# A change to a kernel

A Trainium2 kernel in raw Bass. Each change is traced through the code before it is run; then its result is given, and at the end why.

## The inputs

From the reference program:

~~~python
kernel_name = 'mk_recurrent_d2_jaxref_r4_f5de78'
~~~

The reference program's inputs, by name, type and shape:

~~~text
L0_attn_x: float32 [8, 512, 256]
L0_attn_w_qkv: float32 [768, 256]
L0_attn_w_swiglu: float32 [512, 256]
L0_attn_w_out: float32 [256, 256]
L0_ffn_router_w1: float32 [256, 128]
L0_ffn_router_w2: float32 [128, 16]
L0_ffn_w1: float32 [16, 256, 512]
L0_ffn_w2: float32 [16, 256, 512]
L0_ffn_w3: float32 [16, 512, 256]
L1_attn_ln_scale: float32 [256]
L1_attn_ln_bias: float32 [256]
L1_attn_wq: float32 [256, 256]
L1_attn_wk: float32 [256, 256]
L1_attn_wv: float32 [256, 256]
L1_ffn_Wr: float32 [256, 8]
L1_ffn_rb: float32 [8]
L1_ffn_W1: float32 [8, 256, 512]
L1_ffn_W2: float32 [8, 512, 256]
L1_ffn_W3: float32 [8, 256, 512]
L1_ffn_Ws1: float32 [256, 512]
L1_ffn_Ws2: float32 [512, 256]
L1_ffn_Ws3: float32 [256, 512]
~~~

## The kernel

This version passes the check below. Parts that the changes do not touch are left out, as marked.

~~~python
import numpy as np
import concourse.bass as bass
from concourse import mybir
from contextlib import ExitStack
F32 = mybir.dt.float32
F32R = mybir.dt.float32r
I32 = mybir.dt.int32
U32 = mybir.dt.uint32
ALU = mybir.AluOpType
ACT = mybir.ActivationFunctionType
AX = mybir.AxisListType
P = 128
NB, S, D = 8, 512, 256
NTOK = NB * S
T = S // P
DC = D // P
NT = NTOK // P
RH = 128
E0, FF, CAP = 16, 512, 64
FC = FF // P
E1, TOP = 8, 2
# ... lines 22 to 24 left out
NH, HD = 16, 16
QH = 4
NQ = NH // QH
ROW = D + 2
LN_EPS, LN1_EPS, RMS_EPS, CUM_EPS = 1e-5, 1e-6, 1.1920929e-07, 1e-6
# ... lines 30 to 37 left out
def land(eng, k):
    eng.sem_inc(k.made, 1)
class Steps:
    def __init__(self, eng, sem, per_turn, turn):
        self.eng, self.sem, self.per_turn, self.base, self.n = eng, sem, per_turn, turn * per_turn, 0
    def step(self, ins):
        ins.then_inc(self.sem, 1)
        self.n += 1
    def wait(self, back=0):
        self.eng.wait_ge(self.sem, self.base + (self.n - back))
    def end(self):
        assert self.n == self.per_turn, (self.n, self.per_turn)
# ... lines 50 to 52 left out
    def sb(self, name, shape, dt=F32):
        return self.ctx.enter_context(self.nc.sbuf_tensor(self.tag + name, list(shape), dt))
# ... lines 55 to 63 left out
def normalise_stats(nc, own, k, x, stats, mean_var):
# ... lines 65 to 67 left out
    own.wait()
# ... lines 69 to 71 left out
def layer0_norm(nc, R, k, m, x_b, xn_b, w):
    sb, sem = R.sb, R.sem
# ... lines 74 to 77 left out
    hT = sb("hT", [P, 2, S])
    B = R.banks(8)
    r_in, x_in, xn_out = sem("r_in"), [sem(f"x_in{u}") for u in range(2)], [sem(f"xn_out{u}") for u in range(2)]
    stats_done, veps_done, rstd_done, xn_done = [sem(n) for n in ("stats_done", "veps_done", "rstd_done", "xn_done")]
    xT_ps, xT_sb, h_ps, h_sb, lg_ps, lg_sb, r_done, half_set = [sem(n) for n in ("xT_ps", "xT_sb", "h_ps", "h_sb", "lg_ps", "lg_sb", "r_done", "half_set")]
    with nc.Block() as block:
        @block.sync
        def _(sp):
# ... lines 86 to 92 left out
            sp.dma_start(rw2[:, P - E0:P], w["rw2"]).then_inc(r_in, 16)
# ... lines 94 to 106 left out
        def _(pe):
# ... lines 108 to 116 left out
            def hidden(n):
                pe.wait_ge(xT_sb, n + 1)
                if n >= 2:
                    pe.wait_ge(h_sb, n - 1)
# ... lines 121 to 123 left out
            def logits(n):
                pe.wait_ge(h_sb, n + 1)
                first = (NB - 1 - n) * E0
                nc.tensor.matmul(B[6][:], rw2[:, first:first + P], hT[:, n % 2, :], start=n == 0, stop=n == NB - 1).then_inc(lg_ps, 1)
# ... lines 128 to 137 left out
        def _(act):
            for n in range(NB):
                act.wait_ge(xT_ps, n + 1)
                for ch in range(DC):
                    ins = nc.scalar.activation(m.xnT[:, n, ch, :], B[2 * (n % 2) + ch][:], ACT.Copy)
                ins.then_inc(xT_sb, 1)
# ... lines 144 to 150 stand in the diff
        @block.gpsimd
        def _(pool):
            flat_rstd = rstd[:].rearrange("p b t -> p (b t)")
            flat_var = mv[:, :, :, 1].rearrange("p b t -> p (b t)")
            first = Steps(pool, half_set, 2, 0)
            first.step(nc.gpsimd.memset(m.half[:], -0.5))
            first.step(nc.gpsimd.memset(rw2[:], 0.0))
            first.wait()
            first.end()
            for n in range(NB):
# ... lines 161 to 166 left out
                own.wait()
                own.step(nc.gpsimd.tensor_tensor(small[:, 1, now], small[:, 0, now], flat_var[:, now], ALU.mult))
                own.wait()
                land(pool, k)
                own.step(nc.gpsimd.tensor_scalar(small[:, 2, now], small[:, 1, now], RMS_EPS, None, ALU.add))
                own.wait()
                own.step(nc.gpsimd.tensor_tensor(m.r2[:, now], small[:, 2, now], m.half[:, now], ALU.pow))
                own.wait()
                own.step(nc.gpsimd.tensor_tensor(m.r2sq[:, now], m.r2[:, now], m.r2[:, now], ALU.mult))
                own.step(nc.gpsimd.tensor_scalar(m.r2neg[:, now], m.r2[:, now], -1.0, None, ALU.mult))
                own.wait()
                own.end()
        @block.vector
        def _(dve):
            def statistics(n):
# ... lines 182 to 191 left out
                nc.vector.tensor_scalar(veps[:, n, :], mv[:, n, :, 1], LN_EPS, None, ALU.add).then_inc(veps_done, 1)
# ... lines 193 to 205 left out
def layer0_mix_and_experts(nc, R, k, m, xn_rows, xn_b, f_rows, f_b, xs_g, none_rows, wsw_d, w1_d, w2_d, w3_d):
    sb, sem = R.sb, R.sem
    ST = NB * CAP // P
    BE = NB * E0
# ... lines 210 to 216 stand in the diff
    sg, guT = sb("sg", [P, S]), sb("guT", [P, DC, S])
    raw = [sb(f"raw{i}", s) for i, s in enumerate(([P, DC, FF], [P, DC, FF], [P, FC, D]))]
    w1, w2 = [[[sb(f"{n}{u}{part}", [P, DC, FF], F32R) for part in ("hi", "lo")] for u in range(2)] for n in ("w1", "w2")]
    w3 = [sb("w3" + part, [P, FC, D], F32R) for part in ("hi", "lo")]
    xeT, heT = [[sb(n + part, s, F32R) for part in ("hi", "lo")] for n, s in (("xeT", [P, DC, S]), ("heT", [P, FC, S]))]
    h, sge, ye = sb("h", [P, 2, S]), sb("sge", [P, 2, S]), sb("ye", [P, ST, D])
    xg = [sb(f"xg{u}", [P, ST, D]) for u in range(2)]
    B = R.banks(8)
    GATE, VALUE, YE, QK, V, MIX = B[0], B[1], B[2:4], B[4], B[5], B[6:8]
    filled, xres_in = sem("filled"), sem("xres_in")
    qkv_ps, qkv_sb, ssq_done, scale_done, small_done = [sem(n) for n in ("qkv_ps", "qkv_sb", "ssq_done", "scale_done", "small_done")]
    exp_done, kv_done, sums_done, cum_ps = [sem(n) for n in ("exp_done", "kv_done", "sums_done", "cum_ps")]
    den_steps, y_done, yT_ps, yT_hi, yT_lo = [sem(n) for n in ("den_steps", "y_done", "yT_ps", "yT_hi", "yT_lo")]
    uv_ps, sg_done, gu_done, out_ps, s0_done = [sem(n) for n in ("uv_ps", "sg_done", "gu_done", "out_ps", "s0_done")]
# ... lines 231 to 236 left out
    neg_max, total, inv = sb("neg_max", [P, 1]), sb("total", [P, 1]), sb("inv", [P, 1])
    best, place = sb("best", [P, CAP]), sb("place", [P, CAP], U32)
    row0, row0f = sb("row0", [P, 1], I32), sb("row0f", [P, 1])
    rows, share = sb("rows", [P, 2, CAP]), sb("share", [P, 2, CAP])
    wsum, wsum2, winv = sb("wsum", [P, 1]), sb("wsum2", [P, 1]), sb("winv", [P, 1])
# ... lines 242 to 260 stand in the diff
            def load(i, e):
                if e:
                    sp.wait_ge(w_lo, 3 * (e - 1) + i + 1)
                elif i == 2:
# ... lines 265 to 289 left out
        def _(pe):
            def qkv_(n, t):
                pe.wait_ge(qkv_sb, T * n + t)
                for bank, f0, f1 in ((QK, 0, 2 * D), (V, 2 * D, 3 * D)):
                    for ch in range(DC):
# ... lines 295 to 312 stand in the diff
                    for t in range(T):
                        ins = nc.tensor.transpose(MIX[ch][:, t * P:(t + 1) * P], y[:, t, ch * P:(ch + 1) * P], k.ident[:])
                ins.then_inc(yT_ps, 1)
            def gates(n, j):
# ... lines 317 to 319 left out
                for bank, f in ((MIX[0], DC + j), (MIX[1], j)):
                    ins = product3(nc, bank[:], wsw, yT, [((slice(None), ch, slice(f * P, (f + 1) * P)), (slice(None), ch)) for ch in range(DC)])
# ... lines 322 to 336 left out
            def up(e, f):
# ... lines 338 to 344 left out
            def down(e, i):
# ... lines 346 to 355 left out
            pe.wait_ge(m.w_in, 2 * 16)
            for t in range(T):
                qkv_(0, t)
# ... lines 359 to 374 stand in the diff
                    gates(a, i)
                elif kind == "out":
                    out_(a)
                elif kind == "up":
# ... lines 379 to 384 stand in the diff
        def _(act):
            def squared(n, t):
                act.wait_ge(qkv_sb, T * n + t + 1)
                if t == 0:
                    act.wait_ge(scale_done, n)
                for i in range(2):
                    act.wait_ge(ssq_done, 2 * (T * n + t))
# ... lines 392 to 399 stand in the diff
                for t in range(T):
                    nc.scalar.activation(qkv[:, t, 0:D], qkv[:, t, 0:D], ACT.Exp, scale=scale[:, t, 0:1]).then_inc(exp_done, 1)
            def copy_y(n):
                act.wait_ge(yT_ps, n + 1)
                act.wait_ge(uv_ps, DC * n)
                for ch in range(DC):
                    nc.scalar.activation(yT[0][:, ch, :], MIX[ch][:], ACT.Copy).then_inc(yT_hi, 1)
            def gate(n, j):
                act.wait_ge(uv_ps, DC * n + j + 1)
                act.wait_ge(gu_done, DC * n + j)
                nc.scalar.activation(sg[:], MIX[0][:], ACT.Silu).then_inc(sg_done, 1)
# ... lines 411 to 418 left out
            def high_x(e):
                act.wait_ge(xT_ps, e + 1)
                act.wait_ge(up_ps, FC * e)
                for c, bank in enumerate((GATE, VALUE)):
                    nc.scalar.activation(xeT[0][:, c, :], bank[:], ACT.Copy).then_inc(x_hi, 1)
            def expert_gate(e, f):
                act.wait_ge(up_ps, FC * e + f + 1)
                act.wait_ge(h_done, max(FC * e + f - 1, 0))
                nc.scalar.activation(sge[:, f % 2, :], GATE[:], ACT.Silu).then_inc(sge_done, 1)
# ... lines 428 to 440 left out
            nc.scalar.activation(ex, k.logits[:], ACT.Exp, bias=neg_max[:], accum_out=total[:]).then_inc(choice_exp, 1)
            act.wait_ge(raw_in[2], 16)
            nc.scalar.activation(wsw[0][:], wsw_raw, ACT.Copy).then_inc(yT_hi, 1)
            squared(0, 0)
            for i in range(3):
# ... lines 446 to 454 stand in the diff
                elif kind == "turn":
                    copy_y(a)
                elif kind == "gates":
                    gate(a, i)
                elif kind == "up":
                    if i == 1 and a:
                        high_w(2, a)
                    if i >= 2 and a + 1 < E0:
# ... lines 463 to 471 stand in the diff
        @block.gpsimd
        def _(pool):
            def factors(n):
                own = Steps(pool, small_done, 6, n)
# ... lines 476 to 478 left out
                own.step(nc.gpsimd.tensor_scalar(s[0], ssq[:].rearrange("p t i -> p (t i)"), 1.0 / D, None, ALU.mult))
                own.wait()
                for i in range(2):
                    own.step(nc.gpsimd.tensor_tensor(s[1].rearrange("p (t i) -> p t i", i=2)[:, :, i], s[0].rearrange("p (t i) -> p t i", i=2)[:, :, i],
                                                     m.r2sq[:, n * T:(n + 1) * T], ALU.mult))
                own.wait()
                land(pool, k)
                own.step(nc.gpsimd.tensor_scalar(s[2], s[1], RMS_EPS, None, ALU.add))
                own.wait()
                own.step(nc.gpsimd.tensor_tensor(s[3], s[2], m.half[:, 0:2 * T], ALU.pow))
                own.wait()
                pool.wait_ge(exp_done, 2 * T * n)
                z = s[3].rearrange("p (t i) -> p t i", i=2)
                own.step(nc.gpsimd.tensor_tensor(scale[:, :, 0], z[:, :, 0], m.r2neg[:, n * T:(n + 1) * T], ALU.mult))
# ... lines 493 to 504 stand in the diff
                    pool.wait_ge(xT_ps, e - 1)
                land(pool, k)
                for t in range(ST):
                    nc.gpsimd.indirect_dma_start(xg[u][:, t, :], None, xn_rows, bass.IndirectOffsetOnAxis(k.slot_row[:, e, t:t + 1], 0)).then_inc(xg_in[u], 16)
            def combine(e):
# ... lines 510 to 512 left out
                for t in range(ST):
                    nc.gpsimd.indirect_dma_start(f_rows, bass.IndirectOffsetOnAxis(k.slot_row[:, e, t:t + 1], 0), ye[:, t, :], None,
                                                 compute_op=ALU.add).then_inc(f_out, 16)
            def low_w(i):
                pool.wait_ge(w_hi, i + 1)
                dst = (w1[0], w2[0], w3)[i]
                nc.gpsimd.tensor_tensor(dst[1][:], raw[i][:], dst[0][:].bitcast(F32), ALU.subtract).then_inc(w_lo, 1)
            pool.wait_ge(yT_hi, 1)
            nc.gpsimd.tensor_tensor(wsw[1][:], wsw_raw, wsw[0][:].bitcast(F32), ALU.subtract).then_inc(wsw_lo, 1)
            for i in range(3):
                low_w(i)
# ... lines 524 to 537 stand in the diff
                        if a + 1 < E0:
                            fetch(a + 1)
            combine(E0 - 1)
            pool.wait_ge(f_out, 16 * ST * E0)
        @block.vector
        def _(dve):
            def copy_qkv(n, t):
                dve.wait_ge(qkv_ps, T * n + t + 1)
# ... lines 546 to 576 stand in the diff
                    dve.wait_ge(yT_hi, 1 + DC * n + ch + 1)
                    nc.vector.tensor_tensor(yT[1][:, ch, :], MIX[ch][:], yT[0][:, ch, :].bitcast(F32), ALU.subtract).then_inc(yT_lo, 1)
            def gated(n, j):
# ... lines 580 to 582 left out
                nc.vector.tensor_tensor(guT[:, j, :], MIX[1][:], sg[:], ALU.mult).then_inc(gu_done, 1)
            def residual(n):
# ... lines 585 to 589 left out
                ins.then_inc(s0_done, 1)
            def low_w(i, e):
                dst = (w1[e % 2], w2[e % 2], w3)[i]
                dve.wait_ge(w_hi, 3 * e + i + 1)
                nc.vector.tensor_tensor(dst[1][:], raw[i][:], dst[0][:].bitcast(F32), ALU.subtract).then_inc(w_lo, 1)
            def low_x(e):
                for c, bank in enumerate((GATE, VALUE)):
                    dve.wait_ge(x_hi, DC * e + c + 1)
                    ins = nc.vector.tensor_tensor(xeT[1][:, c, :], bank[:], xeT[0][:, c, :].bitcast(F32), ALU.subtract)
                ins.then_inc(x_lo, 1)
            def hidden(e, f):
                dve.wait_ge(sge_done, FC * e + f + 1)
                dve.wait_ge(h_lo, max(FC * e + f - 1, 0))
                nc.vector.tensor_tensor(h[:, f % 2, :], VALUE[:], sge[:, f % 2, :], ALU.mult).then_inc(h_done, 1)
            def low_h(e, f):
# ... lines 605 to 611 stand in the diff
            dve.wait_ge(choice_exp, 1)
            own.step(nc.vector.reciprocal(inv[:], total[:]))
            own.wait()
            own.step(nc.vector.tensor_scalar(prob[0], ex, inv[:], None, ALU.mult))
            own.wait()
            for r in range(CAP // 8):
                eight, src, dst = best[:, 8 * r:8 * r + 8], prob[r % 2], prob[(r + 1) % 2]
                own.step(nc.vector.max(eight, src))
                own.wait()
                own.step(nc.vector.max_index(place[:, 8 * r:8 * r + 8], eight, src))
                own.step(nc.vector.match_replace(dst, eight, src, -1.0))
                own.wait()
# ... lines 624 to 626 left out
            own.wait()
            own.step(nc.vector.tensor_scalar(wsum2[:], wsum[:], 1e-9, None, ALU.add))
            own.wait()
            own.step(nc.vector.reciprocal(winv[:], wsum2[:]))
            own.wait()
            own.step(nc.vector.tensor_scalar(share[:, 0, :], best[:], winv[:], None, ALU.mult))
            own.step(nc.vector.tensor_scalar(share[:, 1, :], best[:], winv[:], None, ALU.mult))
            own.step(nc.vector.tensor_scalar(rows[:, 0, :], place[:], row0f[:], None, ALU.add))
            own.wait()
            own.end()
            nc.vector.tensor_scalar(rows[:, 1, :], place[:], row0f[:], None, ALU.add).then_inc(choice_done, 1)
            dve.wait_ge(choice_ps, 1)
            for par in range(2):
                half = slice(par * CAP, (par + 1) * CAP)
                for dst, bank in ((k.slot_row, YE[0]), (k.slot_share, YE[1])):
# ... lines 642 to 657 stand in the diff
                    gated(a, i)
                elif kind == "out":
                    residual(a)
                elif kind == "up":
                    hidden(a, i)
                    if i == 1 and a:
                        low_w(2, a)
# ... lines 665 to 674 stand in the diff
    wq, wk, wv, wr = sb("wq", [P, DC, D]), sb("wk", [P, DC, D]), sb("wv", [P, DC, D]), sb("wr", [P, DC, E1])
    lnw, lnb, lnw_row, lnb_row = sb("lnw", [P, DC]), sb("lnb", [P, DC]), sb("lnw_row", [P, D]), sb("lnb_row", [P, D])
    x, f0, g, x1, xn, xa = [[sb(f"{n}{u}", [P, T, D]) for u in range(2)] for n in ("x", "f0", "g", "x1", "xn", "xa")]
# ... lines 678 to 680 left out
    xnT, xaT = [[sb(f"{n}{u}", [P, DC, S]) for u in range(2)] for n in ("xnT", "xaT")]
    hi, lo = sb("hi", [P, 2 * DC, S], F32R), sb("lo", [P, 2 * DC, S], F32R)
    v = [sb(f"v{u}", [P, T, NH, 2 * HD]) for u in range(2)]
    B = R.banks(8)
# ... lines 685 to 691 left out
    def flat(ap):
# ... lines 693 to 695 left out
    with nc.Block() as block:
# ... lines 697 to 736 left out
        def _(pe):
# ... lines 738 to 749 left out
            def project(n, i):
                bank = ring(n, i)
# ... lines 752 to 755 left out
            def logits(n):
                bank = ring(n, 2 * DC)
# ... lines 758 to 784 left out
        def _(act):
            def gate(n):
# ... lines 787 to 789 left out
                nc.scalar.activation(g[n % 2][:], f0[n % 2][:], ACT.Silu).then_inc(g_done, 1)
# ... lines 791 to 803 left out
            def high(n, i):
# ... lines 805 to 807 left out
                nc.scalar.activation(hi[:, i, :], B[4 + entry(n, i) % 2][:], ACT.Copy).then_inc(hi_done, 1)
# ... lines 809 to 820 left out
        def _(pool):
            def deviation(n):
# ... lines 823 to 827 left out
                nc.gpsimd.tensor_tensor(small[:, 0, :], rstd[:], rstd[:], ALU.mult).then_inc(small_done, 1)
                pool.wait_ge(small_done, 3 * n + 1)
                nc.gpsimd.tensor_tensor(small[:, 1, :], small[:, 0, :], mv[:, n % 2, :, 1], ALU.mult).then_inc(small_done, 1)
                pool.wait_ge(small_done, 3 * n + 2)
                land(pool, k)
                nc.gpsimd.tensor_scalar(small[:, 2, :], small[:, 1, :], LN1_EPS, None, ALU.add).then_inc(small_done, 1)
# ... lines 834 to 862 left out
        def _(dve):
            def residual(n):
# ... lines 865 to 867 left out
                nc.vector.tensor_tensor(flat(g[u][:]), flat(g[u][:]), flat(k.rows[:, n]), ALU.mult).then_inc(sg_done, 1)
# ... lines 869 to 872 left out
                nc.vector.tensor_tensor(flat(x1[u][:]), flat(g[u][:]), flat(x[u][:]), ALU.add).then_inc(x1_done, 1)
            def statistics(n):
# ... lines 875 to 889 left out
                nc.vector.tensor_scalar(veps[:], mv[:, n % 2, :, 1], LN_EPS, None, ALU.add).then_inc(veps_done, 1)
# ... lines 891 to 910 left out
            def low(n, i):
# ... lines 912 to 914 left out
                nc.vector.tensor_tensor(lo[:, i, :], B[4 + entry(n, i) % 2][:], hi[:, i, :].bitcast(F32), ALU.subtract).then_inc(ring_free, 1)
            def logits(n):
                dve.wait_ge(ring_ps, entry(n, 2 * DC) + 1)
                nc.vector.tensor_copy(k.logits1[:, n].rearrange("p t e -> p (t e)"), B[4 + entry(n, 2 * DC) % 2][:, 0:T * E1]).then_inc(ring_free, 1)
            def values(n, i):
# ... lines 920 to 922 left out
                nc.vector.tensor_copy(v[n % 2][:, 2 * i:2 * i + 2, :, 0:HD], B[6 + i][:].rearrange("p (t h d) -> p t h d", t=2, d=HD)).then_inc(v_sb, 1)
# ... lines 924 to 953 left out
def layer1_route(nc, R, k, rb_row):
    sb, sem = R.sb, R.sem
    assert TOP == 2
    row, scaled, biased = sb("row", [P, E1]), sb("scaled", [P, NT, E1]), sb("biased", [P, NT, E1])
    best, place = sb("best", [P, NT, 8]), sb("place", [P, NT, 8], U32)
    number, numberf = sb("number", [P, E1], I32), sb("numberf", [P, E1])
# ... lines 960 to 966 stand in the diff
    cnt, cnti, ng, ones8, upto, base = sb("cnt", [P, E1]), sb("cnti", [P, E1], I32), sb("ng", [P, E1]), sb("ones8", [P, E1]), sb("upto", [P, E1]), sb("base", [P, E1])
    past, owner, ownerf, slot = sb("past", [P, NG, E1]), sb("owner", [P, NG]), sb("ownerf", [P, NG]), sb("slot", [P, NT])
    B = R.banks(2)
    made, rb_in, exp_in, exp_done, counted, ranks, own_sem = [sem(n) for n in ("made", "rb_in", "exp_in", "exp_done", "counted", "ranks", "dve")]
    def over(ap, shape, axis):
        return ap.unsqueeze(axis).broadcast_to(shape)
    with nc.Block() as block:
        @block.sync
        def _(sp):
            sp.dma_start(row[:], rb_row).then_inc(rb_in, 16)
        @block.gpsimd
# ... lines 978 to 989 stand in the diff
            act.wait_ge(exp_in, 1)
            nc.scalar.activation(ex[:], lg[:], ACT.Exp).then_inc(exp_done, 1)
        @block.vector
        def _(dve):
            own = Steps(dve, own_sem, 0, 0)
            def do(ins):
# ... lines 996 to 1002 stand in the diff
            own.step(v.memset(ones8[:], 1.0))
            do(v.tensor_scalar(scaled[:], k.logits1[:].rearrange("p b t e -> p (b t) e"), float(D) ** -0.5, None, ALU.mult))
            do(v.tensor_tensor(biased[:], scaled[:], over(row[:], [P, NT, E1], 1), ALU.add))
            for n in range(NT):
                own.step(v.max(best[:, n, :], biased[:, n, :]))
            for n in range(NT):
                own.wait(NT - 1)
                own.step(v.max_index(place[:, n, :], best[:, n, :], biased[:, n, :]))
            own.wait()
# ... lines 1012 to 1014 left out
            own.wait()
            v.tensor_tensor(both[:], hot[0][:], hot[1][:], ALU.add).then_inc(counted, 1)
# ... lines 1017 to 1030 left out
            src, step, turn = tile_total, 1, 0
            while step < NT:
# ... lines 1033 to 1035 left out
                src, step, turn = dst, 2 * step, turn + 1
# ... lines 1037 to 1054 left out
def layer1_attend_and_feed(nc, R, k, qk_v, v_v, xn_b, xs_rows, xs_g, f_rows, fs_b, x1_b, out_b, own, shared):
    sb, sem = R.sb, R.sem
    HALF, K1 = 64, 3 * HD
    KR = K1 + 2
    G, NU, NR = NB * NQ, 2 * T, 3
# ... lines 1060 to 1067 left out
    oT, den, o = sb("oT", [P, S]), sb("den", [P, T * QH]), sb("o", [P, 2, T, QH * HD])
# ... lines 1069 to 1072 left out
    hT = [[sb(f"hT{u}{part}", [P, FC, S], F32R) for part in ("hi", "lo")] for u in range(2)]
    tg, h, xg, y = sb("tg", [P, S]), sb("h", [P, S]), sb("xg", [P, T, ROW]), sb("y", [P, T, D])
    token, weight = [sb(f"token{u}", [P, T], U32) for u in range(4)], [sb(f"weight{u}", [P, T]) for u in range(4)]
# ... lines 1076 to 1078 left out
    th, sums = [raw[i][:].rearrange("p a f -> p (a f)") for i in range(2)], [raw[2][:].rearrange("p a (h d) -> p (a h) d", d=D), xg[:, :, 0:D], y[:]]
# ... lines 1080 to 1082 left out
    GATE, VALUE = GV[:, 0, :], GV[:, 1, :]
    LEAD = NU + 5
# ... lines 1085 to 1093 left out
    xT_ps, x_hi, x_lo, w31_hi, w2_hi, w31_lo, w2_lo, gate_ps, up_ps, tg_done, act_done, h_done, h_hi, h_lo, y_ps, y_done = [
        sem(n) for n in ("xT_ps", "x_hi", "x_lo", "w31_hi", "w2_hi", "w31_lo", "w2_lo", "gate_ps", "up_ps", "tg_done", "act_done", "h_done", "h_hi", "h_lo", "y_ps", "y_done")]
    fs_in, x1_in, th_done, fin_done, sum_done, out_done = [sem(f"fs_in{i}") for i in range(AHEAD)], *(sem(n) for n in ("x1_in", "th_done", "fin_done", "sum_done")), [sem(f"out_done{i}") for i in range(3)]
    def flat(ap):
# ... lines 1098 to 1114 left out
    with nc.Block() as block:
        @block.sync
        def _(sp):
# ... lines 1118 to 1156 left out
            def store(e, i):
                if 0 <= e < NB:
                    sp.wait_ge(y_done, 2 * e + i + 1)
# ... lines 1160 to 1201 left out
            for b in range(NB):
                sp.wait_ge(sum_done, b + 1)
                sp.dma_start(at(out_b, b), sums[b % 3]).then_inc(out_done[b % 3], 16)
# ... lines 1205 to 1207 left out
        def _(pool):
            def scatter_rows(b):
                pool.wait_ge(xg_in, 16 * (b + 1))
                nc.gpsimd.tensor_copy(xg[:].bitcast(I32)[:, :, D], k.token[:, b * T:(b + 1) * T]).then_inc(marked, 1)
# ... lines 1212 to 1219 left out
            def add_o(g):
# ... lines 1221 to 1223 left out
                nc.gpsimd.tensor_tensor(part, part, o[:, g % 2], ALU.add).then_inc(xa_done, 1)
            def marks(x):
                pool.wait_ge(xg_in, 16 * (NB + x + 1))
                if x >= 4:
                    pool.wait_ge(f_out, 16 * T * (x - 3))
                    pool.wait_ge(y_done, 2 * (NB + x - 3))
# ... lines 1230 to 1232 left out
            def low_w(i, v):
                pool.wait_ge(w31_hi, 2 * v + i + 1)
                dst = (w3, w1)[i][place(v)]
                nc.gpsimd.tensor_tensor(dst[1][:], raw[i][:], dst[0][:].bitcast(F32), ALU.subtract).then_inc(w31_lo, 1)
            def combine(x, i):
                pool.wait_ge(f_out, 16 * (T * x + 2 * i))
                pool.wait_ge(marks_set, x + 1)
                pool.wait_ge(y_done, 2 * (NB + x) + i + 1)
                land(pool, k)
                for t in (2 * i, 2 * i + 1):
                    nc.gpsimd.indirect_dma_start(f_rows, bass.IndirectOffsetOnAxis(token[x % 4][:, t:t + 1], 0), y[:, t, :], None,
                                                 compute_op=ALU.add).then_inc(f_out, 16)
# ... lines 1245 to 1272 left out
        def _(pe):
# ... lines 1274 to 1288 left out
            def transpose_max(g):
# ... lines 1290 to 1293 left out
                nc.tensor.transpose(OB[0:QH * T, 0:P], neg_max[:, g % 2].rearrange("p s m -> p (s m)"), k.ident[:]).then_inc(mT_ps, 1)
# ... lines 1295 to 1330 left out
            def up(bank, w, e, c):
# ... lines 1332 to 1337 left out
            def up_gate(e, c):
# ... lines 1339 to 1344 left out
                up(GATE, w3, e, c).then_inc(gate_ps, 1)
            def up_value(e, c):
                if c or e:
                    pe.wait_ge(h_done, FC * e + c)
                up(VALUE, w1, e, c).then_inc(up_ps, 1)
            def down(e, t):
# ... lines 1351 to 1353 left out
                if t % 2 == 0:
                    pe.wait_ge(w2_lo, v + 1)
                    if e or t:
                        pe.wait_ge(y_done, 2 * e + t // 2)
# ... lines 1358 to 1420 left out
        def _(act):
            def exps(g, u):
                j, p = divmod(u, 2)
                act.wait_ge(s_ps, 2 * (NU * g + u + 1))
                if T * g + j >= 2 and p == 0:
                    act.wait_ge(pv_ps, T * g + j - 1)
                nc.scalar.activation(prob[j % 2][:, 2 * p:2 * p + 2, :], score_bank(g, u)[:], ACT.Exp, scale=float(D) ** -0.5).then_inc(p_done, 1)
# ... lines 1428 to 1435 left out
            def high_h(e, f):
# ... lines 1437 to 1439 left out
                nc.scalar.activation(hT[e % 2][0][:, *chunk(f)], pair(h[:]), ACT.Copy).then_inc(h_hi, 1)
# ... lines 1441 to 1457 left out
            def weighted(e, i):
# ... lines 1459 to 1468 left out
                ins.then_inc(y_done, 1)
# ... lines 1470 to 1541 left out
        def _(dve):
# ... lines 1543 to 1550 left out
            def split_max(g):
# ... lines 1552 to 1557 left out
                nc.vector.tensor_tensor(ml[:], OB[0:QH * T, 0:P], mh[:].bitcast(F32), ALU.subtract).then_inc(ml_done, 1)
            def divide(g):
                dve.wait_ge(oT_ps, g + 1)
                v = OB[:].rearrange("p (t h d) -> p (t h) d", t=T, h=QH)
                nc.vector.reciprocal(den[:], v[:, :, HD]).then_inc(den_done, 1)
                dve.wait_ge(den_done, g + 1)
                if g >= 2:
                    dve.wait_ge(xa_done, g - 1)
                nc.vector.tensor_tensor(o[:, g % 2].rearrange("p t (h d) -> p (t h) d", d=HD), v[:, :, 0:HD],
                                        den[:].unsqueeze(2).broadcast_to([P, T * QH, HD]), ALU.mult).then_inc(o_done, 1)
            def hidden(e, f):
                dve.wait_ge(tg_done, FC * e + f + 1)
                nc.vector.scalar_tensor_tensor(tg[:], tg[:], 1.0, GATE[:], ALU.add, ALU.mult).then_inc(act_done, 1)
# ... lines 1571 to 1573 left out
                nc.vector.tensor_tensor(h[:], VALUE[:], tg[:], ALU.mult).then_inc(h_done, 1)
            def low_h(e, f):
                dve.wait_ge(h_hi, FC * e + f + 1)
                nc.vector.tensor_tensor(hT[e % 2][1][:, *chunk(f)], pair(h[:]), hT[e % 2][0][:, *chunk(f)].bitcast(F32), ALU.subtract).then_inc(h_lo, 1)
# ... lines 1578 to 1582 left out
            def low_w2(v):
                dve.wait_ge(w2_hi, v + 1)
                nc.vector.tensor_tensor(w2[place(v)][1][:], raw[2][:], w2[place(v)][0][:].bitcast(F32), ALU.subtract).then_inc(w2_lo, 1)
            def last(b):
                dve.wait_ge(th_done, b + 1)
                nc.vector.scalar_tensor_tensor(th[b % 2], th[b % 2], 1.0, fs[b], ALU.add, ALU.mult).then_inc(fin_done, 1)
                dve.wait_ge(fin_done, 2 * b + 1)
                dve.wait_ge(xa_done, NQ * (b + 1))
                nc.vector.scalar_tensor_tensor(th[b % 2], th[b % 2], 0.5, flat(k.rows[:, b]), ALU.mult, ALU.mult).then_inc(fin_done, 1)
# ... lines 1592 to 1595 left out
                nc.vector.tensor_tensor(sums[b % 3], tiles(th[b % 2]), tiles(x1[b]), ALU.add).then_inc(sum_done, 1)
# ... lines 1597 to 1647 left out
                        last(b)
            divide(G - 1)
            last(NB - 1)
# ... lines 1651 to 1657 stand in the diff
    k.weight, k.slot1, k.owner = R.sb("weight", [P, TOP, NT]), R.sb("slot1", [P, NB, TOP, T], U32), R.sb("owner", [P, NG], I32)
    k.logits1 = R.sb("logits1", [P, NB, T, E1])
    k.made = made = R.sem("made")
    with nc.Block() as block:
        @block.gpsimd
        def _(pool):
            nc.gpsimd.memset(k.ones[:], 1.0).then_inc(made, 1)
            nc.gpsimd.memset(k.ident[:], 0.0).then_inc(made, 1)
# ... lines 1666 to 1674 stand in the diff
            pool.wait_ge(made, 7)
def build(nc, a, out, phases=9):
# ... lines 1677 to 1683 stand in the diff
    xn0, f0 = scratch("xn0", [NTOK, D]), scratch("f0", [NTOK, D])
    fs1, x1 = scratch("fs1", [NTOK + S, D]), scratch("x1", [NTOK, D])
    xn1, v1 = scratch("xn1", [NTOK, D]), scratch("v1", [NTOK, NH * 2 * HD])
# ... lines 1687 to 1689 left out
    with ExitStack() as whole:
        constants(nc, Room(nc, whole, "c_"), k)
        k.rows = Room(nc, whole, "x_").sb("rows", [P, NB, T, D])
        with ExitStack() as stage:
            m = Constants()
            R = Room(nc, stage, "m0_")
# ... lines 1696 to 1698 left out
            m.w_in, m.zeroed = R.sem("w_in"), R.sem("zeroed")
# ... lines 1700 to 1744 left out
~~~

## The check

Each version is built for the chip and then run in the instruction-level simulator with its race detector on. The run must end, and the outputs must be finite and agree with the reference within bounds. A version can fail by a data race, a semaphore race, a deadlock, NaN or inf, wrong values, a read of memory that it has not written, or a refusal by the build. The simulator fills memory that was never written with NaN and refuses most reads of bytes that still belong to an earlier tile. The race detector takes semaphore waits and drains, with what follows from them, as order. Queue order serves between TensorE's matmuls and transposes, except in the row-tile case below; on another engine it does not order a compute instruction's write after an earlier compute instruction's read, whatever the distance. It also counts as data races, when nothing orders them, two engines on one PSUM bank and 32-partition quadrant, reads included; two matmuls from different row tiles of one tiling mode into one bank and quadrant; and two Pool instructions in which different Q7 cores both read or both write the same 16 partitions, the cores being counted from each operand's start partition. A wait on an engine's compute instruction covers its earlier compute instructions. Most reads of SBUF or PSUM bytes last written under another tensor's name are refused, padding included.

## Change 1, to the kernel above

~~~diff
--- before.py
+++ after.py
@@ -144,7 +144,7 @@
                 act.wait_ge(h_ps, n + 1)
                 if n >= 2:
                     act.wait_ge(lg_ps, n - 1)
-                nc.scalar.activation(hT[:, n % 2, :], B[4 + n % 2][:], ACT.Silu).then_inc(h_sb, 1)
+                nc.scalar.activation(hT[:, n % 2, :].rearrange("h (p t) -> h t p", t=T), B[4 + n % 2][:].rearrange("h (t p) -> h t p", t=T), ACT.Silu).then_inc(h_sb, 1)
             act.wait_ge(lg_ps, NB)
             nc.scalar.activation(k.logits[:], B[6][:], ACT.Copy).then_inc(lg_sb, 1)
             act.wait_ge(lg_sb, 1)
@@ -210,7 +210,7 @@
     assert BE == P and 2 * CAP == P
     small, ssq, scale = sb("small", [P, 4, 2 * T]), sb("ssq", [P, T, 2]), sb("scale", [P, T, 2])
     squares = sb("squares", [P, 2, D])
-    qkv, wkv, sums = sb("qkv", [P, T, 3 * D]), sb("wkv", [P, T, 2 * D]), sb("sums", [P, 2, 2 * D])
+    qkv, wkv = sb("qkv", [P, T, 3 * D]), sb("wkv", [P, T, 2 * D])
     den, rec, y = sb("den", [P, 2, D]), sb("rec", [P, 2, D]), sb("y", [P, T, D])
     wsw = [sb("wsw" + part, [P, DC, 2 * D], F32R) for part in ("hi", "lo")]
     yT = [sb("yT" + part, [P, DC, S], F32R) for part in ("hi", "lo")]
@@ -242,19 +242,18 @@
     choice_ps, choice_exp, choice_done, choice_steps, wsw_lo = [sem(n) for n in ("choice_ps", "choice_exp", "choice_done", "choice_steps", "wsw_lo")]
     LISTED, SLOTS = 2, 6
     wsw_raw = raw[2][:].rearrange("p (c f) d -> p c (f d)", c=DC)
-    mixing = [("qkv", 0, t) for t in range(T)]
-    for n in range(NB):
-        if n:
-            mixing += [("qkv", n, 3), ("turn", n - 1, 0), ("gates", n - 1, 0), ("gates", n - 1, 1), ("out", n - 1, 0)]
-        mixing += [("sum", n, t) for t in range(T)]
-        if n + 1 < NB:
-            mixing += [("qkv", n + 1, t) for t in range(3)]
-    mixing += [("turn", NB - 1, 0), ("gates", NB - 1, 0), ("gates", NB - 1, 1), ("out", NB - 1, 0)]
-    expert = [(kind, e, i) for e in range(E0) for kind, i in [("up", f) for f in range(FC)] + [("down", 0), ("down", 1)]]
-    FIRST = T + 6
-    order, LEAD = expert[:FC], FC
-    for i in range(len(expert) - LEAD):
-        order += [expert[LEAD + i]] + mixing[FIRST + i:FIRST + i + 1]
+    order = []
+    for e in range(E0):
+        n, steps = e // 2 + 1, [("turn", e // 2, 0), ("gates", e // 2, 0), ("gates", e // 2, 1), ("out", e // 2, 0)]
+        for f in range(FC):
+            order.append(("up", e, f))
+            if e % 2:
+                order.append(steps[f])
+            elif n < NB:
+                order.append(("qkv", n, f))
+        order += [("down", e, 0), ("down", e, 1)]
+    def next_batch(e):
+        return (e + 1) // 2 if e % 2 and e + 1 < E0 else 0
     with nc.Block() as block:
         @block.sync
         def _(sp):
@@ -295,18 +294,10 @@
                         ins = nc.tensor.matmul(bank[:, 0:f1 - f0], m.xnT[:, n, ch, t * P:(t + 1) * P], m.wqkv[:, ch, f0:f1],
                                                start=ch == 0, stop=ch == DC - 1)
                 ins.then_inc(qkv_ps, 1)
-            def sum_(n, t):
-                pe.wait_ge(kv_done, T * n + t + 1)
-                if t < 2:
-                    pe.wait_ge(s0_done, n)
-                else:
-                    pe.wait_ge(y_done, T * n + t - 1)
-                    pe.wait_ge(sums_done, 2 * n + t - 1)
-                ins = nc.tensor.matmul(MIX[t % 2][:], k.upper[:], wkv[:, t, :], start=True, stop=t == 0)
-                if t:
-                    before = wkv[:, 0, :] if t == 1 else sums[:, t - 2, :]
-                    ins = nc.tensor.matmul(MIX[t % 2][:], k.ones[:], before, start=False, stop=True)
-                ins.then_inc(cum_ps, 1)
+            def sum_(n):
+                pe.wait_ge(sums_done, 3 * (n + 1))
+                pe.wait_ge(s0_done, n)
+                nc.tensor.matmul(MIX[0][:], k.strict[:], wkv[:, T - 1, :], start=True, stop=True).then_inc(cum_ps, 1)
             def turn_(n):
                 pe.wait_ge(y_done, T * (n + 1))
                 for ch in range(DC):
@@ -359,16 +350,11 @@
             pe.wait_ge(choice_done, LISTED)
             nc.tensor.transpose(YE[0][:, 0:P], rows[:].rearrange("p a c -> p (a c)"), k.ident[:])
             nc.tensor.transpose(YE[1][:, 0:P], share[:].rearrange("p a c -> p (a c)"), k.ident[:]).then_inc(choice_ps, 1)
-            for t in range(T):
-                sum_(0, t)
-            qkv_(1, 0)
             transpose_x(0)
-            qkv_(1, 1)
+            sum_(0)
             for kind, a, i in order:
                 if kind == "qkv":
                     qkv_(a, i)
-                elif kind == "sum":
-                    sum_(a, i)
                 elif kind == "turn":
                     turn_(a)
                 elif kind == "gates":
@@ -379,6 +365,8 @@
                     up(a, i)
                 elif kind == "down":
                     down(a, i)
+                    if i == 0 and next_batch(a):
+                        sum_(next_batch(a))
                     if i == 0 and a + 1 < E0:
                         transpose_x(a + 1)
         @block.scalar
@@ -392,8 +380,7 @@
                     nc.scalar.activation(squares[:, i, :], qkv[:, t, i * D:(i + 1) * D], ACT.Square, accum_out=ssq[:, t, i:i + 1]).then_inc(ssq_done, 1)
             def exps(n):
                 act.wait_ge(scale_done, n + 1)
-                act.wait_ge(cum_ps, T * n)
-                act.wait_ge(sums_done, 2 * n)
+                act.wait_ge(cum_ps, n)
                 act.wait_ge(y_done, T * n)
                 for t in range(T):
                     nc.scalar.activation(wkv[:, t, 0:D], qkv[:, t, D:2 * D], ACT.Exp, scale=scale[:, t, 1:2]).then_inc(exp_done, 1)
@@ -446,9 +433,7 @@
                 high_w(i, 0)
                 squared(0, i + 1)
             exps(0)
-            squared(1, 0)
             high_x(0)
-            squared(1, 1)
             for kind, a, i in order:
                 if kind == "qkv":
                     squared(a, i)
@@ -463,9 +448,9 @@
                         high_w(i - 2, a + 1)
                     expert_gate(a, i)
                     high_h(a, i)
+                    if i == 0 and next_batch(a):
+                        exps(next_batch(a))
                 elif kind == "down":
-                    if i == 0 and a % 2 and a + 1 < E0:
-                        exps((a + 1) // 2)
                     if i == 0 and a + 1 < E0:
                         high_x(a + 1)
                     weighted(a, i)
@@ -493,12 +478,11 @@
                 nc.gpsimd.tensor_tensor(scale[:, :, 1], z[:, :, 1], m.r2[:, n * T:(n + 1) * T], ALU.mult).then_inc(scale_done, 1)
                 own.wait()
                 own.end()
-            def partial(n):
-                pool.wait_ge(kv_done, T * (n + 1))
-                pool.wait_ge(cum_ps, T * n)
-                nc.gpsimd.tensor_tensor(sums[:, 0, :], wkv[:, 0, :], wkv[:, 1, :], ALU.add).then_inc(sums_done, 1)
-                pool.wait_ge(sums_done, 2 * n + 1)
-                nc.gpsimd.tensor_tensor(sums[:, 1, :], sums[:, 0, :], wkv[:, 2, :], ALU.add).then_inc(sums_done, 1)
+            def prefix(n):
+                for t in range(1, T):
+                    pool.wait_ge(kv_done, T * n + t + 1)
+                    pool.wait_ge(sums_done, 3 * n + t - 1)
+                    nc.gpsimd.tensor_tensor(wkv[:, t, :], wkv[:, t - 1, :], wkv[:, t, :], ALU.add).then_inc(sums_done, 1)
             def fetch(e):
                 u = e % 2
                 if e >= 2:
@@ -524,14 +508,14 @@
             factors(0)
             pool.wait_ge(choice_done, SLOTS)
             fetch(0)
-            partial(0)
+            prefix(0)
             fetch(1)
             pool.wait_ge(m.zeroed, NB * 16)
             for kind, a, i in order:
                 if kind == "qkv" and i == T - 1:
                     factors(a)
-                elif kind == "down" and i == 0 and a % 2 and a + 1 < E0:
-                    partial((a + 1) // 2)
+                elif kind == "up" and i == 1 and next_batch(a):
+                    prefix(next_batch(a))
                 elif kind == "up" and i == 0:
                     if a:
                         combine(a - 1)
@@ -546,31 +530,31 @@
                 if t == 0:
                     dve.wait_ge(exp_done, 2 * T * n)
                     dve.wait_ge(kv_done, T * n)
-                    dve.wait_ge(y_done, T * n)
+                if n:
+                    dve.wait_ge(y_done, T * (n - 1) + t + 1)
                 nc.vector.tensor_copy(qkv[:, t, 0:2 * D], QK[:])
                 nc.vector.tensor_copy(qkv[:, t, 2 * D:], V[:, 0:D]).then_inc(qkv_sb, 1)
             def keys_values(n):
-                dve.wait_ge(cum_ps, T * n)
-                dve.wait_ge(sums_done, 2 * n)
                 for t in range(T):
                     dve.wait_ge(exp_done, 2 * T * n + t + 1)
                     nc.vector.scalar_tensor_tensor(wkv[:, t, D:], qkv[:, t, 2 * D:], m.r2[:, n * T + t:n * T + t + 1], wkv[:, t, 0:D],
                                                    ALU.mult, ALU.mult).then_inc(kv_done, 1)
             def divide(n, t):
-                own = Steps(dve, den_steps, 3, T * n + t)
-                bank, eq = MIX[t % 2], qkv[:, t, 0:D]
-                dve.wait_ge(cum_ps, T * n + t + 1)
+                own = Steps(dve, den_steps, 4, T * n + t)
+                total = MIX[0]
+                dve.wait_ge(cum_ps, n + 1)
                 dve.wait_ge(exp_done, 2 * T * n + T + t + 1)
-                own.step(nc.vector.scalar_tensor_tensor(den[:, t % 2, :], bank[:, 0:D], CUM_EPS, eq, ALU.add, ALU.mult))
-                own.wait()
-                own.step(nc.vector.scalar_tensor_tensor(rec[:, t % 2, :], bank[:, 0:D], CUM_EPS, den[:, t % 2, :], ALU.add, ALU.add))
+                own.step(nc.vector.scalar_tensor_tensor(den[:, t % 2, :], total[:, 0:D], CUM_EPS, wkv[:, t, 0:D], ALU.add, ALU.add))
+                if t == 0:
+                    dve.wait_ge(yT_ps, n)
+                own.step(nc.vector.tensor_tensor(y[:, t, :], total[:, D:2 * D], wkv[:, t, D:2 * D], ALU.add))
+                own.wait(1)
+                own.step(nc.vector.scalar_tensor_tensor(rec[:, t % 2, :], qkv[:, t, 0:D], 1.0, den[:, t % 2, :], ALU.add, ALU.mult))
                 own.wait()
                 own.step(nc.vector.reciprocal(den[:, t % 2, :], rec[:, t % 2, :]))
                 own.wait()
                 own.end()
-                if t == 0:
-                    dve.wait_ge(yT_ps, n)
-                nc.vector.tensor_tensor(y[:, t, :], bank[:, D:2 * D], den[:, t % 2, :], ALU.mult).then_inc(y_done, 1)
+                nc.vector.tensor_tensor(y[:, t, :], y[:, t, :], den[:, t % 2, :], ALU.mult).then_inc(y_done, 1)
                 dve.wait_ge(y_done, T * n + t + 1)
             def low_y(n):
                 for ch in range(DC):
@@ -605,7 +589,7 @@
                 dve.wait_ge(h_hi, FC * e + f + 1)
                 nc.vector.tensor_tensor(heT[1][:, f, :], h[:, f % 2, :], heT[0][:, f, :].bitcast(F32), ALU.subtract).then_inc(h_lo, 1)
             own = Steps(dve, choice_steps, 4 + 3 * (CAP // 8) + 6, 0)
-            own.step(nc.vector.tensor_scalar(row0[:], k.token[:, 0:1], 4, 9, ALU.logical_shift_right, ALU.logical_shift_left))
+            own.step(nc.vector.tensor_scalar(row0[:], k.token[:, 0:1], 6, 9, ALU.logical_shift_right, ALU.logical_shift_left))
             own.wait()
             own.step(nc.vector.tensor_copy(row0f[:], row0[:]))
             nc.vector.tensor_reduce(neg_max[:], k.logits[:], AX.X, ALU.max, negate=True).then_inc(choice_done, 1)
@@ -642,16 +626,10 @@
                     src = bank[half, 0:P].rearrange("p (t i e) -> p i e t", i=2, e=E0)[:, par]
                     nc.vector.tensor_copy(dst[half], src).then_inc(choice_done, 1)
             keys_values(0)
-            for t in range(T):
-                divide(0, t)
-            copy_qkv(1, 0)
             low_x(0)
-            copy_qkv(1, 1)
             for kind, a, i in order:
                 if kind == "qkv":
                     copy_qkv(a, i)
-                elif kind == "sum":
-                    divide(a, i)
                 elif kind == "turn":
                     low_y(a)
                 elif kind == "gates":
@@ -665,10 +643,16 @@
                     if i >= 2 and a + 1 < E0:
                         low_w(i - 2, a + 1)
                     low_h(a, i)
-                elif kind == "down" and i == 0:
-                    if a % 2 and a + 1 < E0:
-                        keys_values((a + 1) // 2)
-                    if a + 1 < E0:
+                    if a == 0:
+                        divide(0, i)
+                    elif a % 2 == 0 and i < 2:
+                        divide(a // 2, 2 + i)
+                    if i == 1 and next_batch(a):
+                        keys_values(next_batch(a))
+                elif kind == "down":
+                    if next_batch(a):
+                        divide(next_batch(a), i)
+                    if i == 0 and a + 1 < E0:
                         low_x(a + 1)
 def layer1_prepare(nc, R, k, x_b, f0_b, x1_b, xn_b, v_b, qk_d, w):
     sb, sem = R.sb, R.sem
@@ -960,7 +944,7 @@
     group, groupf = sb("group", [P, NG], I32), sb("groupf", [P, NG])
     chosen = sb("chosen", [P, NT, TOP])
     hot = [sb(f"hot{i}", [P, NT, E1]) for i in range(TOP)]
-    tmp, both, strict = sb("tmp", [P, NT, E1]), sb("both", [P, NT, E1]), sb("strict", [P, P])
+    tmp, both = sb("tmp", [P, NT, E1]), sb("both", [P, NT, E1])
     lg, ex, top, total = sb("lg", [P, TOP, NT]), sb("ex", [P, TOP, NT]), sb("top", [P, NT]), sb("total", [P, NT])
     run = [sb(f"run{i}", [P, NT, E1]) for i in range(2)]
     tile_total = sb("tile_total", [P, NT, E1])
@@ -978,12 +962,11 @@
         def _(pool):
             nc.gpsimd.iota(number[:], pattern=[[1, E1]], base=0, channel_multiplier=0).then_inc(made, 1)
             nc.gpsimd.iota(group[:], pattern=[[1, NG]], base=0, channel_multiplier=0).then_inc(made, 1)
-            nc.gpsimd.tensor_tensor(strict[:], k.upper[:], k.ident[:], ALU.subtract).then_inc(made, 1)
         @block.tensor
         def _(pe):
             pe.wait_ge(counted, 1)
             flat = both[:].rearrange("p n e -> p (n e)")
-            nc.tensor.matmul(B[0][:, 0:NT * E1], strict[:], flat, start=True, stop=True)
+            nc.tensor.matmul(B[0][:, 0:NT * E1], k.strict[:], flat, start=True, stop=True)
             nc.tensor.matmul(B[1][:, 0:NT * E1], k.ones[:], flat, start=True, stop=True).then_inc(ranks, 1)
         @block.scalar
         def _(act):
@@ -996,7 +979,7 @@
                 own.step(ins)
                 own.wait()
             v = nc.vector
-            dve.wait_ge(made, 3)
+            dve.wait_ge(made, 2)
             dve.wait_ge(rb_in, 16)
             own.step(v.tensor_copy(numberf[:], number[:]))
             own.step(v.tensor_copy(groupf[:], group[:]))
@@ -1651,7 +1634,7 @@
 class Constants:
     pass
 def constants(nc, R, k):
-    k.ident, k.ones, k.upper = R.sb("ident", [P, P]), R.sb("ones", [P, P]), R.sb("upper", [P, P])
+    k.ident, k.ones, k.strict = R.sb("ident", [P, P]), R.sb("ones", [P, P]), R.sb("strict", [P, P])
     k.pad, k.token = R.sb("pad", [P, T, ROW]), R.sb("token", [P, NT], I32)
     k.logits = R.sb("logits", [P, S])
     k.slot_row, k.slot_share = R.sb("slot_row", [P, E0, NB * CAP // P], U32), R.sb("slot_share", [P, E0, NB * CAP // P])
@@ -1666,9 +1649,9 @@
             pool.wait_ge(made, 2)
             nc.gpsimd.affine_select(out=k.ident[:], in_=k.ident[:], compare_op=ALU.not_equal, fill=1.0,
                                     base=0, pattern=[[-1, P]], channel_multiplier=1).then_inc(made, 1)
-            nc.gpsimd.affine_select(out=k.upper[:], in_=k.ones[:], compare_op=ALU.is_ge, fill=0.0,
-                                    base=0, pattern=[[1, P]], channel_multiplier=-1).then_inc(made, 1)
-            nc.gpsimd.iota(k.token[:], pattern=[[P, NT]], base=0, channel_multiplier=1).then_inc(made, 1)
+            nc.gpsimd.affine_select(out=k.strict[:], in_=k.ones[:], compare_op=ALU.is_ge, fill=0.0,
+                                    base=-1, pattern=[[1, P]], channel_multiplier=-1).then_inc(made, 1)
+            nc.gpsimd.iota(k.token[:], pattern=[[S, NB], [1, T]], base=0, channel_multiplier=T).then_inc(made, 1)
             nc.gpsimd.memset(k.pad[:], 0.0).then_inc(made, 1)
             pool.wait_ge(made, 6)
             nc.gpsimd.iota(k.pad[:].bitcast(I32)[:, :, D:D + 1], pattern=[[P, T], [0, 1]], base=NTOK, channel_multiplier=1).then_inc(made, 1)
@@ -1677,7 +1660,7 @@
     def scratch(name, shape, dt=F32):
         return nc.dram_tensor(name, list(shape), dt).ap()
     def tiled(ap, t=T):
-        return ap.rearrange("(b t p) d -> b p t d", t=t, p=P)
+        return ap.rearrange("(b p t) d -> b p t d", t=t, p=P)
     def chunked(ap):
         return ap.rearrange("(c p) f -> p c f", p=P)
     x = a["x"].rearrange("b s d -> (b s) d")
~~~

### Trace

1. The hunks, in order.
- `hT` is written with a permuted free axis from `B[4 + n % 2]`.
- `sums` goes, and `order` is rebuilt with `next_batch`.
- PE: `sum_` becomes one matmul into `MIX[0]`.
- ACT: `exps` waits change and its call moves to up 0.
- Pool: `partial` becomes `prefix`, in place on `wkv`.
- DVE: `copy_qkv`, `keys_values` and `divide` change waits and arithmetic. `row0` shifts by 6.
- Route: local `strict` goes and `made` drops to 2.
- Constants: `k.upper` becomes `k.strict`; `k.token` and `tiled` change layout.

2. Layout. `BE == P` with `E0 = 16` gives NB = 8, T = 4, NT = 32. `tiled` now puts token 512b + 4p + t at partition p, tile t. The iota `[[S, NB], [1, T]]` with multiplier 4 gives that number over 8·4 = 32 elements, the width of `k.token`. Its output is 2-D while the pattern has two levels; the element counts agree, and iota is Pool work in the Trainium skill's engine table.

3. Are layer 0 expert choices still in token numbers? PSUM column t·128+p is written to `hT` column 4p+t, so `k.logits` columns are token positions. `k.token[:, 0:1]` is now 4p; 4p >> 6 = p >> 4, and << 9 gives 512 times the batch. Partition 127: 508 >> 6 = 7, giving 3584. `place` plus that is a flat row, matching `xn_rows`. Both views of the activation have shape [P, 4, 128]. The layout closes here.

4. The cumulative sum. `strict` keeps 1 where j − p − 1 ≥ 0, so as lhsT it sums partitions k < m. `prefix` makes `wkv[:, t]` the sum over tiles 0..t in one partition. Total plus prefix therefore covers exactly tokens up to 4p+t. `divide` forms den = total + eps + prefix, rec = (eq + 1)·den, and y = numerator / rec. The old form was (cum + eps)·eq + (cum + eps), the same value.

5. Step counts in `divide`: den, y, rec and reciprocal make 4, matching `Steps(dve, den_steps, 4, ...)`. `own.wait(1)` after two steps waits for base + 1, the den write; the next full wait covers y and rec. The final multiply comes after a full wait, and `y_done` is waited on before the next divide. Reuse of `den[:, t % 2]` and `rec` is thus ordered.

6. `prefix(n)`: t = 1 waits `sums_done` 3n, t = 2 3n+1, t = 3 3n+2; each adds one. For n = 1, t = 1 needs `kv_done` 6, which covers tiles 0 and 1. DVE's read of `wkv[:, t, 0:D]` in `keys_values` precedes that increment, and ACT's write precedes it through `exp_done`. Could Pool overwrite something unread? DVE's reads are finished, and PE reads only tile 3, after `sums_done` 3(n+1). The batch 7 value is 24 = 3·8. All operands are SBUF, starting at partition 0, so no Q7 core crossing occurs.

7. Reuse of `wkv`: `exps(n)` waits `cum_ps` ≥ n (the matmul of n−1 has read, hence all its prefixes ended) and `y_done` ≥ 4n (divides ended). Does `keys_values(n)`, which lost its `cum_ps` and `sums_done` waits, race? Its `exp_done` wait of 2Tn + t + 1 follows ACT's waits, so PE and Pool are ordered transitively, and DVE itself waited on `y_done`.

8. `copy_qkv(n, t)` waits `y_done` 4(n−1)+t+1. For (1, 0) that is 1, for (1, 3) 4, for (7, 3) 28. This protects the eq part of exactly tile t. The k and v parts are protected at t = 0 by `exp_done` 8n and `kv_done` 4n, which remain. The query exps are all covered by 8n as well.

9. `MIX[0]` ownership. `sum_(n)` waits `s0_done` n, so batch n−1's output chain is finished. `turn_` then waits `y_done` T(n+1), after every divide has read the total. Is `MIX[1]` free at turn n? PE has seen `s0_done` n at the sum, which follows gates and out of n−1. The body of `out_` is left out; its order relative to qkv and sum is the same as before: qkv(n+1, 3), turn n, gates, out n, sum n+1, qkv(n+2, 0). The total occupies 512 fp32 columns, one 2 KiB bank, the per-matmul limit in the Trainium skill's PSUM page.

10. Schedule start. PE runs `transpose_x(0)`, needing Pool's `fetch(0)`, which precedes `prefix(0)` on Pool. `prefix(0)` needs `keys_values(0)`, which DVE runs right after the slot copies that release `fetch(0)`. ACT runs `exps(0)` then `high_x(0)`; DVE runs `low_x(0)` next. `sum_(0)` gets `sums_done` 3 without any divide. No cycle forms.

11. Expert 0: DVE's up f ends with `divide(0, f)`, then `copy_qkv(1, f)` waits for `y_done` f+1, just produced. PE's qkv(1, f) waits `qkv_sb` 4+f, from the preceding copy. Pool's `factors(1)` runs after qkv(1, 3) and needs `exp_done` 8, from `exps(0)`.

12. Expert 1: ACT up 0 calls `exps(1)`, needing `scale_done` 2, `cum_ps` 1, `y_done` 4; all lie earlier in the order. DVE up 1 calls `keys_values(1)`; Pool up 1, after `combine(0)` and `fetch(2)`, calls `prefix(1)`. PE's `sum_(1)` after down(1, 0) needs `sums_done` 6 and `s0_done` 1 from out 0 at up 3. DVE at down(1, 0) does `divide(1, 0)` before `low_x(2)`, while ACT waits in `high_x(2)` for PE's `transpose_x(2)`; PE reaches that after `sum_(1)`, which waits on neither ACT's weighted nor DVE's divide. This closes without a cycle.

13. Middle and end. Expert 2n: divides 2 and 3 come at up 0 and up 1, before copies 2 and 3 of batch n+1, and before turn n at expert 2n+1. `next_batch` gives 1..7 for e = 1..13 and 0 at e = 15. Expert 14 issues no qkv since n = 8; its divides (7, 2) and (7, 3) still run, and expert 15 turns batch 7. Every batch gets 4 divides: 32 `y_done`.

14. Constants and route. `strict` takes `upper`'s place in the increment count, so `made` 7 holds. Route keeps two iotas, matching `made` 2. Ranks there change only slot order, still distinct through the strict sum and tile sums. Pad ids NTOK + 128t + p remain distinct in any slot order.

15. Do other views follow the layout? Lines 1700 to 1744, which build `v_v` and `qk_v`, are left out. A layer 1 key view that loads tokens in another order than the value view would pair keys with wrong values; no printed line shows that. No printed mask makes layer 1 depend on tile order, and its scatter uses `k.token`.

16. Weighing. No printed line yields a race, a cycle or a wrong count. The riskiest new access is the in-place `prefix` on `wkv`, closed by `kv_done` before it and by `exps` waiting `cum_ps` n and `y_done` 4n after it. The residual risk is an unseen view of token order. The forecast is a pass.

Verdict before the run: it passes the check (chance of passing: 80 in 100).

### Result

The version passed the check.

## Why change 1 passed

A near version deadlocked:

~~~text
DeadlockException: Deadlock detected!
simulate(): machine quiescent with 14 timeline(s) still parked — deadlock:
  Core 0: DVE is stuck at I-7647 (EventSemaphore, just before kernel.py:984): r1_made (Sem195) is 2 and must be >= 3. Everything found on this core that adds to it has run; PL I-7634 (Iota, kernel.py:964) is the last in program order.
  Core 0: PL is stuck at I-7848 (EventSemaphore, just before kernel.py:1219): barrier_Pool_Activation_PE_DVE_SP_gather (Sem96) is 1 and must be >= 4. SP I-23387 (Drain, just after kernel.py:1187) would add 1, but comes 1278 instructions after I-7846, where SP is stuck; 6 more instructions would add to it.
[cut]
~~~

From that version to this one:

~~~diff
--- before.py
+++ after.py
@@ -980,5 +980,5 @@
                 own.wait()
             v = nc.vector
-            dve.wait_ge(made, 3)
+            dve.wait_ge(made, 2)
             dve.wait_ge(rb_in, 16)
             own.step(v.tensor_copy(numberf[:], number[:]))
~~~

In `layer1_route`, Pool used to raise `made` three times: two `iota` instructions and the `tensor_tensor` that built the local `strict`. The change deletes that third instruction because `k.strict` now comes from `constants`. DVE's wait had to fall with it, and `dve.wait_ge(made, 2)` equals the two increments left.

The near version kept `dve.wait_ge(made, 3)`. Its message names this exactly: `r1_made` "is 2 and must be >= 3", everything that adds to it has run, and the last adder is Pool's `Iota` I-7634. DVE I-7647 therefore never proceeds. Pool's stop at a barrier missing arrivals from other engines is likely a consequence.

The rule comes from the code and the message: a wait above the total of all increments to its semaphore cannot be met.

`k.strict` replaces `k.upper` increment for increment, so the wait on 7 in `constants` stays right. With `base=-1` it holds the matrix the deleted subtraction made.

The rewritten mixing also holds. `kv_done` orders the in-place `prefix` after `keys_values`, and `exps(n)` waits `cum_ps` n and `y_done` 4n before refilling `wkv`. The pass covers the whole version; those waits removed singly were not run.

On a chip. No chip run of this version is shown, and a pass in the simulator leaves that open.

The trace in hindsight. The forecast was right. Step 14 closed the near version's fault: "Route keeps two iotas, matching `made` 2". Steps 6 and 7 closed `wkv`, with 3n + 3 = 24 for batch 7, and steps 10 to 13 found no cycle. Step 9 leaned on the left-out body of `out_`, and step 15 on left-out lines that build the layer 1 views; the pass settles the doubt about token order within the check's bounds and the race doubt in the simulator.

To carry over. When a change deletes an instruction that increments a semaphore, recount the increments left and lower each wait on that semaphore that counted the deleted one to match, including waits on other engines.
